# A change to a kernel

A Trainium2 kernel in raw Bass. Each change is traced through the code before it is run; then its result is given, and at the end why.

## The kernel

This version passes the check below.

~~~python
from contextlib import ExitStack
import concourse.bass as bass
from concourse import mybir
F32 = mybir.dt.float32
I32 = mybir.dt.int32
ALU = mybir.AluOpType
ACT = mybir.ActivationFunctionType
P = 128
Q = 32
F = 27
D = 128
PACK = P // Q
HF = (F - 1) // 2
SLOTS = HF + 1
NC = (SLOTS + PACK - 1) // PACK
SPARE = Q - F
R = 125
MAXC = 10
SCALARS = (2, 5, 7)
HOT = 8
EARLY = (0, 0, 2, 2, 2, 1, 1, 2)
def bottom_places():
    places, first = [], 0
    used = SLOTS % PACK
    if used:
        places.append((0, Q * (PACK - used), Q * used, NC - 1))
        first = Q * (PACK - used)
    for k in range(SLOTS):
        count = min(SPARE, D - first)
        if count > 0:
            places.append((first, count, Q * (k % PACK) + F, k // PACK))
            first += count
    assert first == D
    return places
def build_tower(nc, bottom, ids, ids_hot, tables, gathered, hot, w_bottom, w_inter, b1, w2, b2, w3, ident_in, hot_row_in, mask_in, out):
    B = bottom.shape[0]
    T = B // P
    N1 = w_inter.shape[2]
    M1 = N1 // P
    N2 = w2.shape[2]
    M2 = N2 // P
    G = len(gathered)
    H = len(hot)
    GROUPS = [list(range(f, min(f + 4, G))) for f in range(0, G, 4)]
    NG = len(GROUPS)
    NROWS = 3
    NTAB = 4
    HALF = Q // 2
    chunks = [tables[f].shape[0] // R for f in hot]
    WT = max(chunks) * D
    before = [sum(chunks[:n]) for n in range(H + 1)]
    NOV, NOS = 6, 4
    NDIST = 2
    by_vector = [(n, c) for n in range(H) for c in range(chunks[n]) if c % 8 not in SCALARS]
    by_scalar = [(n, c) for n in range(H) for c in range(chunks[n]) if c % 8 in SCALARS]
    def chunk_number(made, j):
        n, c = made[j]
        return before[n] + c
    def made_before(made, n, c=0):
        return sum(m < (n, c) for m in made)
    F32R = mybir.dt.float32r
    with ExitStack() as ctx:
        def sb(name, shape, dt=F32):
            return ctx.enter_context(nc.sbuf_tensor(name, shape, dt))
        def ps(name, shape):
            return ctx.enter_context(nc.psum_tensor(name, shape, F32))
        def sem(name):
            return ctx.enter_context(nc.semaphore(name))
        ids_sb = sb("ids_sb", [P, T, F], I32)
        rows = sb("rows", [P, NROWS, G, D])
        xt = sb("xt", [D, T, P, F])
        bot = sb("bot", [P, T, D])
        bot_t = sb("bot_t", [D, T, P])
        ident = sb("ident", [P, P])
        wb = sb("wb", [P, 2, N1])
        wbs = sb("wbs", [P, N1])
        wi = sb("wi", [P, NC, N1])
        w2_sb = sb("w2_sb", [P, M1, N2])
        w3_sb = sb("w3_sb", [P, M2])
        b1_sb = sb("b1_sb", [P, M1])
        b2_sb = sb("b2_sb", [P, M2])
        z = sb("z", [P, NC, T, P])
        h1 = sb("h1", [P, 2, M1, P])
        h2 = sb("h2", [P, 2, M2, P])
        y_sb = sb("y_sb", [1, B])
        mask = sb("mask", [P, NC], I32)
        hot_row = sb("hot_row", [P, 2, 2, MAXC])
        ids_i = sb("ids_i", [H, B], I32)
        ids_r = sb("ids_r", [H, B], F32R)
        spread = sb("spread", [H, H, P], F32R)
        tab = sb("tab", [R, NTAB, WT])
        tab_hi = sb("tab_hi", [R, 3, WT], F32R)
        tab_lo = sb("tab_lo", [R, 3, WT], F32R)
        onehot_v = sb("onehot_v", [R, NOV, B], F32R)
        onehot_s = sb("onehot_s", [R, NOS, B], F32R)
        distance = sb("distance", [R, NDIST, B])
        NTP = 2
        HM = M1 // 2
        tp = [ps(f"tp{k}", [P, 4, P]) for k in range(NTP)]
        gram = ps("gram", [P, Q, Q])
        h1_bank = [ps(f"h1_bank{k}", [P, 512]) for k in range(2)]
        h1_ps = [h1_bank[k][:, 0:HM * P].rearrange("p (m b) -> p m b", m=HM) for k in range(2)]
        h2_ps = ps("h2_ps", [P, 512])
        y_ps = ps("y_ps", [P, 512])
        ids_ps_v = [h2_ps, y_ps]
        ids_ps_s = [gram[:, k * HALF:(k + 1) * HALF, :].rearrange("p q c -> p (q c)") for k in range(2)]
        hot_ps = h1_bank
        last_h2_ps = [h2_ps[:, 0:P], tp[0][:, 0, :]]
        ids_in = sem("ids_in")
        ident_in_s = sem("ident_in")
        bot_in = sem("bot_in")
        wb_in = sem("wb_in")
        wi_in = sem("wi_in")
        w2_in = sem("w2_in")
        small_in = sem("small_in")
        row_in = [[sem(f"row_in{t}_{g}") for g in range(NG)] for t in range(T)]
        ids_hot_in = sem("ids_hot_in")
        hot_row_in_s = sem("hot_row_in_s")
        mask_in_s = sem("mask_in_s")
        tab_in = [sem(f"tab_in{k}") for k in range(NTAB)]
        ids_cast = sem("ids_cast")
        ids_v_spread = sem("ids_v_spread")
        ids_s_spread = sem("ids_s_spread")
        hi_ready = sem("hi_ready")
        lo_ready = sem("lo_ready")
        onehot_v_ready = sem("onehot_v_ready")
        onehot_s_ready = sem("onehot_s_ready")
        distance_ready = sem("distance_ready")
        onehot_used = sem("onehot_used")
        hot_copied = sem("hot_copied")
        turned = sem("turned")
        tp_copied_v = sem("tp_copied_v")
        tp_copied_s = sem("tp_copied_s")
        wbs_ready = sem("wbs_ready")
        wbs_placed = sem("wbs_placed")
        bottom_placed = sem("bottom_placed")
        z_zeroed = sem("z_zeroed")
        gram_ready = sem("gram_ready")
        far_columns = sem("far_columns")
        packed = sem("packed")
        h1_done = sem("h1_done")
        h1_v_ready = sem("h1_v_ready")
        h1_s_ready = sem("h1_s_ready")
        h2_done = sem("h2_done")
        h2_ready = sem("h2_ready")
        y_done = sem("y_done")
        y_ready = sem("y_ready")
        last_h2_done = sem("last_h2_done")
        last_h2_ready = [sem(f"last_h2_ready{m}") for m in range(M2)]
        out_done = sem("out_done")
        def bank(t, g):
            return 1 + t * NG + g
        early_before = [sum(EARLY[:n]) for n in range(H + 1)]
        EARLY_BANKS = early_before[H]
        def early(n):
            return range(early_before[n], early_before[n + 1])
        def copied_by(n):
            return (tp_copied_v, n // 2 + 1) if n % 2 == 0 else (tp_copied_s, (n + 1) // 2)
        def evacuate(copy, eng, n):
            eng.wait_ge(turned, n + 1)
            if n == 0:
                return copy(bot_t[:, :, :], tp[0][:, 0:T, :])
            t, g = (n - 1) // NG, (n - 1) % NG
            fs = GROUPS[g]
            src = tp[n % NTP][:, 0:len(fs), :].rearrange("d f b -> d b f")
            return copy(xt[:, t, :, fs[0]:fs[-1] + 1], src)
        def pack_operands(t, s, g, first):
            n = len(range(g, SLOTS, PACK))
            src = gram[Q * s:Q * s + F, :, first + g:first + g + PACK * (n - 1) + 1:PACK].rearrange("i q c -> i c q")
            return z[Q * g:Q * g + F, 0:n, t, Q * s:Q * s + Q], src, n
        block = ctx.enter_context(nc.Block())
        @block.sync
        def _(sp):
            sp.dma_start(ids_sb[:, :, :], ids.rearrange("(t p) f -> p t f", p=P)).then_inc(ids_in, 16)
            def load_table(n):
                src = tables[hot[n]].rearrange("(p c) d -> p (c d)", c=chunks[n])
                for p0, p1 in ((0, R // 16 * 16), (R // 16 * 16, R)):
                    sp.dma_start(tab[p0:p1, n % NTAB, 0:chunks[n] * D], src[p0:p1, :]).then_inc(tab_in[n % NTAB], 16)
            sp.dma_start(ids_i[:, :], ids_hot).then_inc(ids_hot_in, 16)
            sp.dma_start(ident[:, :], ident_in).then_inc(ident_in_s, 16)
            load_table(0)
            sp.dma_start(hot_row[:, :, :, :], hot_row_in).then_inc(hot_row_in_s, 16)
            for n in range(1, min(NTAB, H)):
                load_table(n)
            sp.dma_start(bot[:, :, :], bottom.rearrange("(t p) d -> p t d", p=P)).then_inc(bot_in, 16)
            sp.dma_start(wb[:, :, :], w_bottom).then_inc(wb_in, 16)
            for n in range(NTAB, H):
                sp.wait_ge(hi_ready, n - NTAB + 1)
                sp.wait_ge(lo_ready, n - NTAB + 1)
                load_table(n)
            sp.dma_start(wi[:, :, :], w_inter).then_inc(wi_in, 16)
            sp.dma_start(mask[:, :], mask_in).then_inc(mask_in_s, 16)
            sp.wait_ge(z_zeroed, 1)
            sp.wait_ge(*copied_by(0))
            for row, count, p, c in bottom_places():
                sp.dma_start(z[p:p + count, c, :, :], bot_t[row:row + count, :, :]).then_inc(bottom_placed, 16)
            sp.wait_ge(wi_in, 16)
            sp.wait_ge(wbs_ready, 1)
            for row, count, p, c in bottom_places():
                sp.dma_start(wi[p:p + count, c, :], wbs[row:row + count, :]).then_inc(wbs_placed, 16)
            sp.dma_start(b1_sb[:, :], b1).then_inc(small_in, 16)
            sp.dma_start(b2_sb[:, :], b2).then_inc(small_in, 16)
            sp.dma_start(w3_sb[:, :], w3).then_inc(small_in, 16)
            sp.dma_start(w2_sb[:, :, :], w2).then_inc(w2_in, 16)
            sp.wait_ge(y_ready, T)
            sp.dma_start(out.rearrange("b o -> o b"), y_sb[:, :]).then_inc(out_done, 16)
            sp.wait_ge(out_done, 16)
        @block.gpsimd
        def _(pool):
            pool.wait_ge(ids_in, 16)
            for t in range(T):
                for g, fs in enumerate(GROUPS):
                    if t >= NROWS:
                        pool.wait_ge(turned, bank(t - NROWS, g) + 1)
                    for k in fs:
                        f = gathered[k]
                        pool.indirect_dma_start(
                            rows[:, t % NROWS, k, :], None, tables[f],
                            bass.IndirectOffsetOnAxis(ap=ids_sb[:, t, f:f + 1], axis=0),
                        ).then_inc(row_in[t][g], 16)
        @block.tensor
        def _(pe):
            def spread_ids(n):
                if n == 0:
                    pe.wait_ge(ids_cast, 2)
                if n >= 2:
                    pe.wait_ge(onehot_v_ready, made_before(by_vector, n - 1))
                    pe.wait_ge(onehot_s_ready, made_before(by_scalar, n - 1))
                pe.matmul(ids_ps_v[n % 2][0:R, :], spread[:, n, 0:R], ids_r[:, :], start=True,
                          stop=True).then_inc(ids_v_spread, 1)
                pe.matmul(ids_ps_s[n % 2][0:R, :], spread[:, n, 0:R], ids_r[:, :],
                          start=True,
                          stop=True).then_inc(ids_s_spread, 1)
            def turn_bank(n):
                if n >= NTP:
                    pe.wait_ge(*copied_by(n - NTP))
                if n == 0:
                    pe.wait_ge(ident_in_s, 16)
                    pe.wait_ge(bot_in, 16)
                    sources = [bot[:, t, :] for t in range(T)]
                else:
                    t, g = (n - 1) // NG, (n - 1) % NG
                    pe.wait_ge(row_in[t][g], 16 * len(GROUPS[g]))
                    sources = [rows[:, t % NROWS, f, :] for f in GROUPS[g]]
                for k, source in enumerate(sources):
                    last = pe.transpose(tp[n % NTP][:, k, :], source, ident[:, :])
                last.then_inc(turned, 1)
            for n in range(min(2, H)):
                spread_ids(n)
            for n in range(H):
                pe.wait_ge(hi_ready, n + 1)
                if n >= 2:
                    pe.wait_ge(hot_copied, n - 1)
                for c in range(chunks[n]):
                    if (n, c) in by_vector:
                        j = by_vector.index((n, c))
                        pe.wait_ge(onehot_v_ready, j + 1)
                        onehot = onehot_v[:, j % NOV, :]
                    else:
                        j = by_scalar.index((n, c))
                        pe.wait_ge(onehot_s_ready, j + 1)
                        onehot = onehot_s[:, j % NOS, :]
                    cols = slice(c * D, (c + 1) * D)
                    pe.matmul(hot_ps[n % 2][:, :], tab_hi[:, n % 3, cols], onehot, start=(c == 0), stop=False)
                    if c == 0:
                        pe.wait_ge(lo_ready, n + 1)
                    pe.matmul(hot_ps[n % 2][:, :], tab_lo[:, n % 3, cols], onehot,
                              start=False, stop=(c == chunks[n] - 1)).then_inc(onehot_used, 1)
                    for k, b in enumerate(early(n)):
                        if c == 2 + 3 * k:
                            turn_bank(b)
                if n + 2 < H:
                    spread_ids(n + 2)
            def turn(t, groups):
                for g in groups:
                    if bank(t, g) >= EARLY_BANKS:
                        turn_bank(bank(t, g))
            def grams(t):
                pe.wait_ge(*copied_by(bank(t, NG - 1)))
                pe.wait_ge(*copied_by(bank(t, NG - 2)))
                if t == 0:
                    pe.wait_ge(hot_copied, H)
                    pe.wait_ge(onehot_s_ready, len(by_scalar))
                if t >= 1:
                    pe.wait_ge(packed, PACK * t)
                for pair in (range(0, PACK // 2), range(PACK // 2, PACK)):
                    for q in range(Q):
                        for s in pair:
                            x = xt[:, t, Q * s + q, :]
                            last = pe.matmul(gram[Q * s:Q * s + F, q, 0:F], x, x, start=True, stop=True)
                    last.then_inc(gram_ready, 1)
            def layer1(t, m):
                if m == 0:
                    if t == 0:
                        pe.wait_ge(wbs_placed, 16 * len(bottom_places()))
                        pe.wait_ge(bottom_placed, 16 * len(bottom_places()))
                    pe.wait_ge(packed, PACK * (t + 1))
                if t >= 1 and m % HM == 0:
                    pe.wait_ge(h1_s_ready if m == 0 else h1_v_ready, t)
                psum, cols = h1_ps[m // HM][:, m % HM, :], slice(m * P, (m + 1) * P)
                for c in range(NC):
                    last = pe.matmul(psum, wi[:, c, cols], z[:, c, t, :], start=(c == 0), stop=(c == NC - 1))
                if m % HM == HM - 1:
                    last.then_inc(h1_done, 1)
            def layer2(t):
                if t == 0:
                    pe.wait_ge(w2_in, 16)
                pe.wait_ge(h1_s_ready, t + 1)
                pe.wait_ge(h1_v_ready, t + 1)
                if t == 0:
                    pe.wait_ge(onehot_v_ready, len(by_vector))
                if t >= 1:
                    pe.wait_ge(h2_ready, t)
                for m in range(M2):
                    for c in range(M1):
                        last = pe.matmul(h2_ps[:, m * P:(m + 1) * P], w2_sb[:, c, m * P:(m + 1) * P],
                                         h1[:, t % 2, c, :], start=(c == 0), stop=(c == M1 - 1))
                last.then_inc(h2_done, 1)
            def layer3(t):
                if t == 0:
                    pe.wait_ge(small_in, 48)
                pe.wait_ge(h2_ready, t + 1)
                if t >= 1:
                    pe.wait_ge(y_ready, t)
                for m in range(M2):
                    last = pe.matmul(y_ps[0:1, 0:P], w3_sb[:, m:m + 1], h2[:, t % 2, m, :],
                                     start=(m == 0), stop=(m == M2 - 1))
                last.then_inc(y_done, 1)
            for t in range(T):
                turn(t, [0, 1])
                if t >= 1:
                    layer1(t - 1, 0)
                turn(t, [2])
                if t >= 1:
                    layer1(t - 1, 1)
                turn(t, [3])
                if t >= 1:
                    for m in range(HM, M1):
                        layer1(t - 1, m)
                if t >= 2:
                    layer3(t - 2)
                turn(t, range(4, NG))
                grams(t)
                if t >= 1:
                    layer2(t - 1)
            layer3(T - 2)
            t = T - 1
            for m in range(M1):
                layer1(t, m)
            pe.wait_ge(h2_ready, t)
            for c in range(M1):
                if c % HM == 0:
                    pe.wait_ge(h1_s_ready if c == 0 else h1_v_ready, T)
                for m in range(M2):
                    last = pe.matmul(last_h2_ps[m], w2_sb[:, c, m * P:(m + 1) * P], h1[:, t % 2, c, :],
                                     start=(c == 0), stop=(c == M1 - 1))
                    if c == M1 - 1:
                        last.then_inc(last_h2_done, 1)
            pe.wait_ge(y_ready, t)
            for m in range(M2):
                pe.wait_ge(last_h2_ready[m], 1)
                last = pe.matmul(y_ps[0:1, 0:P], w3_sb[:, m:m + 1], h2[:, t % 2, m, :],
                                 start=(m == 0), stop=(m == M2 - 1))
            last.then_inc(y_done, 1)
        @block.vector
        def _(dve):
            dve.wait_ge(ids_hot_in, 16)
            dve.tensor_copy(ids_r[:, :], ids_i[:, :]).then_inc(ids_cast, 1)
            dve.memset(z[0:Q * (SLOTS % PACK), NC - 1, :, :], 0.0).then_inc(z_zeroed, 1)
            def split_low(n):
                dve.wait_ge(hi_ready, n + 1)
                if n >= 3:
                    dve.wait_ge(onehot_used, before[n - 2])
                w = chunks[n] * D
                dve.tensor_tensor(tab_lo[:, n % 3, 0:w], tab[:, n % NTAB, 0:w], tab_hi[:, n % 3, 0:w].bitcast(F32),
                                  ALU.subtract).then_inc(lo_ready, 1)
            def move_banks(banks):
                for n in banks:
                    if n % 2 == 0:
                        evacuate(dve.tensor_copy, dve, n).then_inc(tp_copied_v, 1)
            dve.wait_ge(hot_row_in_s, 16)
            for n in range(H):
                dve.wait_ge(ids_v_spread, n + 1)
                for c in range(chunks[n]):
                    if n == 0 and c == 1:
                        split_low(0)
                    if n + 1 < H and c == chunks[n] // 2:
                        split_low(n + 1)
                    if (n, c) not in by_vector:
                        continue
                    j = by_vector.index((n, c))
                    if j >= NOV:
                        dve.wait_ge(onehot_used, chunk_number(by_vector, j - NOV) + 1)
                    dve.tensor_scalar(onehot_v[:, j % NOV, :], ids_ps_v[n % 2][0:R, :],
                                      hot_row[0:R, 0, int(chunks[n] != MAXC), c:c + 1], None,
                                      ALU.is_equal).then_inc(onehot_v_ready, 1)
                move_banks(early(n))
                if n == H - 3:
                    dve.wait_ge(wb_in, 16)
                    dve.tensor_tensor(wbs[:, :], wb[:, 0, :], wb[:, 1, :], ALU.add).then_inc(wbs_ready, 1)
            def move(t, groups):
                move_banks([bank(t, g) for g in groups if bank(t, g) >= EARLY_BANKS])
            def near_columns(t):
                if t == 0:
                    dve.wait_ge(mask_in_s, 16)
                for s in range(PACK):
                    dve.wait_ge(far_columns, PACK * t + s + 1)
                    for g in range(PACK):
                        cells, columns, n = pack_operands(t, s, g, 0)
                        where = mask[Q * g:Q * g + F, 0:n].unsqueeze(2).broadcast_to([F, n, Q])
                        last = dve.copy_predicated(cells, where, columns)
                    last.then_inc(packed, 1)
            def hidden1(t):
                if t == 0:
                    dve.wait_ge(small_in, 48)
                dve.wait_ge(h1_done, 2 * t + 2)
                if t >= 2:
                    dve.wait_ge(h2_done, t - 1)
                for k in range(HM):
                    last = dve.tensor_scalar(h1[:, t % 2, HM + k, :], h1_ps[1][:, k, :], b1_sb[:, HM + k:HM + k + 1],
                                             0.0, ALU.add, ALU.max)
                last.then_inc(h1_v_ready, 1)
            def hidden2(t):
                dve.wait_ge(h2_done, t + 1)
                if t >= 2:
                    dve.wait_ge(y_done, t - 1)
                for m in range(M2):
                    last = dve.tensor_scalar(h2[:, t % 2, m, :], h2_ps[:, m * P:(m + 1) * P],
                                             b2_sb[:, m:m + 1], 0.0, ALU.add, ALU.max)
                last.then_inc(h2_ready, 1)
            def output(t):
                dve.wait_ge(y_done, t + 1)
                dve.tensor_copy(y_sb[0:1, t * P:(t + 1) * P], y_ps[0:1, 0:P]).then_inc(y_ready, 1)
            for t in range(T):
                move(t, [0, 1, 2, 3])
                if t >= 1:
                    hidden1(t - 1)
                if t >= 2:
                    output(t - 2)
                move(t, range(4, NG))
                near_columns(t)
                if t >= 1:
                    hidden2(t - 1)
            output(T - 2)
            hidden1(T - 1)
            dve.wait_ge(last_h2_done, 2)
            dve.wait_ge(y_done, T - 2)
            dve.tensor_scalar(h2[:, (T - 1) % 2, 1, :], last_h2_ps[1], b2_sb[:, 1:2], 0.0,
                              ALU.add, ALU.max).then_inc(last_h2_ready[1], 1)
            output(T - 1)
        @block.scalar
        def _(act):
            def split_high(n):
                act.wait_ge(tab_in[n % NTAB], 32 * (n // NTAB + 1))
                if n >= 3:
                    act.wait_ge(onehot_used, before[n - 2])
                w = chunks[n] * D
                act.copy(tab_hi[:, n % 3, 0:w], tab[:, n % NTAB, 0:w]).then_inc(hi_ready, 1)
            act.wait_ge(ident_in_s, 16)
            act.copy(spread[:, :, :], ident[0:H, 0:H].unsqueeze(2).broadcast_to([H, H, P])).then_inc(ids_cast, 1)
            def onehots(n):
                if n == 0:
                    act.wait_ge(hot_row_in_s, 16)
                act.wait_ge(ids_s_spread, n + 1)
                of_table = range(made_before(by_scalar, n), made_before(by_scalar, n + 1))
                for some in [of_table[k:k + 2] for k in range(0, len(of_table), 2)]:
                    for j in some:
                        c = by_scalar[j][1]
                        if j >= NDIST:
                            act.wait_ge(onehot_s_ready, j - NDIST + 1)
                        act.activation(distance[:, j % NDIST, :], ids_ps_s[n % 2][0:R, :], ACT.Abs,
                                       bias=hot_row[0:R, 1, int(chunks[n] != MAXC), c:c + 1]).then_inc(distance_ready, 1)
                    for j in some:
                        act.wait_ge(distance_ready, j + 1)
                        if j >= NOS:
                            act.wait_ge(onehot_used, chunk_number(by_scalar, j - NOS) + 1)
                        act.activation(onehot_s[:, j % NOS, :], distance[:, j % NDIST, :], ACT.Relu,
                                       bias=1.0, scale=-1.0).then_inc(onehot_s_ready, 1)
            def move_banks(banks):
                for n in banks:
                    if n % 2 == 1:
                        evacuate(act.copy, act, n).then_inc(tp_copied_s, 1)
            for n in range(min(2, H)):
                split_high(n)
            onehots(0)
            for n in range(H):
                if n + 1 < H:
                    onehots(n + 1)
                if n + 2 < H:
                    split_high(n + 2)
                move_banks(early(n))
                act.wait_ge(onehot_used, before[n + 1])
                act.copy(xt[:, :, :, G + n], hot_ps[n % 2][:, :].rearrange("d (t b) -> d t b", t=T)).then_inc(hot_copied, 1)
            def move(t, groups):
                move_banks([bank(t, g) for g in groups if bank(t, g) >= EARLY_BANKS])
            def all_far_columns(t):
                if t == 0:
                    act.wait_ge(z_zeroed, 1)
                for s in range(PACK):
                    act.wait_ge(gram_ready, 2 * t + s // (PACK // 2) + 1)
                    for g in range(PACK):
                        cells, columns, _ = pack_operands(t, s, g, HF)
                        last = act.copy(cells, columns)
                    last.then_inc(far_columns, 1)
            def hidden1(t):
                if t == 0:
                    act.wait_ge(small_in, 48)
                act.wait_ge(h1_done, 2 * t + 1)
                if t >= 2:
                    act.wait_ge(h2_done, t - 1)
                for k in range(HM):
                    last = act.activation(h1[:, t % 2, k, :], h1_ps[0][:, k, :], ACT.Relu, bias=b1_sb[:, k:k + 1])
                last.then_inc(h1_s_ready, 1)
            for t in range(T):
                move(t, [0, 1, 2])
                if t >= 1:
                    hidden1(t - 1)
                move(t, range(3, NG))
                all_far_columns(t)
            hidden1(T - 1)
            act.wait_ge(last_h2_done, 1)
            act.wait_ge(y_done, T - 2)
            act.activation(h2[:, (T - 1) % 2, 0, :], last_h2_ps[0], ACT.Relu,
                           bias=b2_sb[:, 0:1]).then_inc(last_h2_ready[0], 1)
def kernel(**inputs):
    import numpy as np
    import concourse.bacc as bacc
    from concourse.bass_utils import run_bass_kernel_spmd
    nc = bacc.Bacc("TRN2", target_bir_lowering=False, num_devices=1)
    w1 = np.asarray(inputs["W_top1"])
    n1 = w1.shape[1]
    tables = [np.asarray(inputs[f"tbl_{f}"]) for f in range(F)]
    hot = sorted(sorted(range(F), key=lambda f: (tables[f].shape[0], f))[:HOT])
    gathered = [f for f in range(F) if f not in hot]
    order = gathered + hot
    w_inter = np.zeros((P, NC, n1), w1.dtype)
    mask = np.zeros((P, NC), np.int32)
    for k in range(SLOTS):
        for r in range(F):
            far = k <= r < k + HF
            mask[Q * (k % PACK) + r, k // PACK] = not far
            if far or (k < SLOTS - 1 and r != k + HF):
                i, j = order[r], order[k + HF if far else k]
                i, j = max(i, j), min(i, j)
                w_inter[Q * (k % PACK) + r, k // PACK] = w1[D + i * (i - 1) // 2 + j]
    c, p = np.arange(MAXC), np.arange(P)[:, None]
    hot_row = np.stack([p * MAXC + c, p * 8 + c], axis=1)
    hot_row = np.stack([hot_row, -hot_row], axis=1).astype(np.float32)
    w_bottom = np.ascontiguousarray(np.stack([w1[:D], w1[-D:]], axis=1))
    def columns(a):
        a = np.asarray(a)
        return np.ascontiguousarray(a.reshape((a.shape[0] // P, P) + a.shape[1:]).swapaxes(0, 1))
    arrays = {
        "bottom": np.asarray(inputs["r_bottom_mlp_out"]), "ids": np.asarray(inputs["ids"]),
        "w_bottom": w_bottom, "w_inter": w_inter, "b1": columns(inputs["b_top1"]),
        "w2": columns(inputs["W_top2"]), "b2": columns(inputs["b_top2"]),
        "w3": columns(np.asarray(inputs["W_top3"])[:, 0]), "ident": np.eye(P, dtype=np.float32),
    }
    arrays["ids_hot"] = np.ascontiguousarray(arrays["ids"].T[hot])
    arrays["hot_row"] = hot_row
    arrays["mask"] = mask
    for f in range(F):
        arrays[f"tbl_{f}"] = tables[f]
    ap = {k: nc.dram_tensor(k + "_dram", a.shape, mybir.dt.from_np(a.dtype), kind="ExternalInput").ap() for k, a in arrays.items()}
    out = nc.dram_tensor("y_dram", (arrays["bottom"].shape[0], 1), F32, kind="ExternalOutput").ap()
    build_tower(nc, ap["bottom"], ap["ids"], ap["ids_hot"], [ap[f"tbl_{f}"] for f in range(F)], gathered, hot,
                ap["w_bottom"], ap["w_inter"],
                ap["b1"], ap["w2"], ap["b2"], ap["w3"], ap["ident"], ap["hot_row"], ap["mask"], out)
    r = run_bass_kernel_spmd(nc, [{k + "_dram": a for k, a in arrays.items()}], core_ids=[0])
    return r.results[0]["y_dram"]
~~~

## The check

Each version is built for the chip and then run in the instruction-level simulator with its race detector on. The run must end, and the outputs must be finite and agree with the reference within bounds. A version can fail by a data race, a semaphore race, a deadlock, NaN or inf, wrong values, a read of memory that it has not written, or a refusal by the build. The simulator fills memory that was never written with NaN and refuses most reads of bytes that still belong to an earlier tile.

## Change 1, to the kernel above

~~~diff
--- before.py
+++ after.py
@@ -17,8 +17,8 @@
 R = 125
 MAXC = 10
 SCALARS = (2, 5, 7)
-HOT = 8
-EARLY = (0, 0, 2, 2, 2, 1, 1, 2)
+HOT = 9
+EARLY = (0, 0, 2, 2, 2, 1, 1, 1, 2)
 def bottom_places():
     places, first = [], 0
     used = SLOTS % PACK
@@ -44,7 +44,7 @@
     GROUPS = [list(range(f, min(f + 4, G))) for f in range(0, G, 4)]
     NG = len(GROUPS)
     NROWS = 3
-    NTAB = 4
+    NTAB = 3
     HALF = Q // 2
     chunks = [tables[f].shape[0] // R for f in hot]
     WT = max(chunks) * D
@@ -150,6 +150,9 @@
         out_done = sem("out_done")
         def bank(t, g):
             return 1 + t * NG + g
+        AHEAD = [{}, {1: bank(2, 0), 3: bank(2, 1), 7: bank(2, 2)}, {1: bank(3, 0), 5: bank(3, 1)},
+                 {1: bank(3, 2), 5: bank(3, 3)}]
+        AHEAD_BANKS = [n for banks in AHEAD for n in banks.values()]
         early_before = [sum(EARLY[:n]) for n in range(H + 1)]
         EARLY_BANKS = early_before[H]
         def early(n):
@@ -273,7 +276,7 @@
                     spread_ids(n + 2)
             def turn(t, groups):
                 for g in groups:
-                    if bank(t, g) >= EARLY_BANKS:
+                    if bank(t, g) >= EARLY_BANKS and bank(t, g) not in AHEAD_BANKS:
                         turn_bank(bank(t, g))
             def grams(t):
                 pe.wait_ge(*copied_by(bank(t, NG - 1)))
@@ -281,9 +284,9 @@
                 if t == 0:
                     pe.wait_ge(hot_copied, H)
                     pe.wait_ge(onehot_s_ready, len(by_scalar))
-                if t >= 1:
-                    pe.wait_ge(packed, PACK * t)
                 for pair in (range(0, PACK // 2), range(PACK // 2, PACK)):
+                    if t >= 1:
+                        pe.wait_ge(packed, PACK * (t - 1) + pair[-1] + 1)
                     for q in range(Q):
                         for s in pair:
                             x = xt[:, t, Q * s + q, :]
@@ -326,23 +329,23 @@
                     last = pe.matmul(y_ps[0:1, 0:P], w3_sb[:, m:m + 1], h2[:, t % 2, m, :],
                                      start=(m == 0), stop=(m == M2 - 1))
                 last.then_inc(y_done, 1)
-            for t in range(T):
-                turn(t, [0, 1])
-                if t >= 1:
-                    layer1(t - 1, 0)
-                turn(t, [2])
-                if t >= 1:
-                    layer1(t - 1, 1)
-                turn(t, [3])
-                if t >= 1:
-                    for m in range(HM, M1):
-                        layer1(t - 1, m)
+            turn(0, range(NG))
+            turn(1, range(NG))
+            grams(0)
+            for t in range(1, T):
+                if t < T - 1:
+                    grams(t)
+                for m in range(M1):
+                    layer1(t - 1, m)
+                    if m in AHEAD[t]:
+                        turn_bank(AHEAD[t][m])
+                layer2(t - 1)
                 if t >= 2:
                     layer3(t - 2)
-                turn(t, range(4, NG))
-                grams(t)
-                if t >= 1:
-                    layer2(t - 1)
+                if t + 1 < T - 1:
+                    turn(t + 1, range(NG))
+            turn(T - 1, range(NG))
+            grams(T - 1)
             layer3(T - 2)
             t = T - 1
             for m in range(M1):
@@ -399,7 +402,8 @@
                     dve.wait_ge(wb_in, 16)
                     dve.tensor_tensor(wbs[:, :], wb[:, 0, :], wb[:, 1, :], ALU.add).then_inc(wbs_ready, 1)
             def move(t, groups):
-                move_banks([bank(t, g) for g in groups if bank(t, g) >= EARLY_BANKS])
+                move_banks([bank(t, g) for g in groups
+                            if bank(t, g) >= EARLY_BANKS and bank(t, g) not in AHEAD_BANKS])
             def near_columns(t):
                 if t == 0:
                     dve.wait_ge(mask_in_s, 16)
@@ -431,16 +435,21 @@
             def output(t):
                 dve.wait_ge(y_done, t + 1)
                 dve.tensor_copy(y_sb[0:1, t * P:(t + 1) * P], y_ps[0:1, 0:P]).then_inc(y_ready, 1)
-            for t in range(T):
-                move(t, [0, 1, 2, 3])
-                if t >= 1:
-                    hidden1(t - 1)
+            move(0, range(NG))
+            move(1, range(NG))
+            near_columns(0)
+            for t in range(1, T):
+                if t < T - 1:
+                    near_columns(t)
+                move_banks(AHEAD[t].values())
+                hidden1(t - 1)
+                hidden2(t - 1)
                 if t >= 2:
                     output(t - 2)
-                move(t, range(4, NG))
-                near_columns(t)
-                if t >= 1:
-                    hidden2(t - 1)
+                if t + 1 < T - 1:
+                    move(t + 1, range(NG))
+            move(T - 1, range(NG))
+            near_columns(T - 1)
             output(T - 2)
             hidden1(T - 1)
             dve.wait_ge(last_h2_done, 2)
@@ -492,7 +501,8 @@
                 act.wait_ge(onehot_used, before[n + 1])
                 act.copy(xt[:, :, :, G + n], hot_ps[n % 2][:, :].rearrange("d (t b) -> d t b", t=T)).then_inc(hot_copied, 1)
             def move(t, groups):
-                move_banks([bank(t, g) for g in groups if bank(t, g) >= EARLY_BANKS])
+                move_banks([bank(t, g) for g in groups
+                            if bank(t, g) >= EARLY_BANKS and bank(t, g) not in AHEAD_BANKS])
             def all_far_columns(t):
                 if t == 0:
                     act.wait_ge(z_zeroed, 1)
@@ -511,12 +521,19 @@
                 for k in range(HM):
                     last = act.activation(h1[:, t % 2, k, :], h1_ps[0][:, k, :], ACT.Relu, bias=b1_sb[:, k:k + 1])
                 last.then_inc(h1_s_ready, 1)
-            for t in range(T):
-                move(t, [0, 1, 2])
-                if t >= 1:
-                    hidden1(t - 1)
-                move(t, range(3, NG))
-                all_far_columns(t)
+            move(0, range(NG))
+            move(1, range(NG))
+            all_far_columns(0)
+            for t in range(1, T):
+                if t < T - 1:
+                    all_far_columns(t)
+                move_banks(n for m, n in AHEAD[t].items() if m < HM)
+                hidden1(t - 1)
+                move_banks(n for m, n in AHEAD[t].items() if m >= HM)
+                if t + 1 < T - 1:
+                    move(t + 1, range(NG))
+            move(T - 1, range(NG))
+            all_far_columns(T - 1)
             hidden1(T - 1)
             act.wait_ge(last_h2_done, 1)
             act.wait_ge(y_done, T - 2)
~~~

### Trace

1. The diff, hunk by hunk.
   - Constants: `HOT` 8 to 9, `EARLY` gets nine entries. These touch G, H, `GROUPS`, `rows`, `spread` and `ids_i`/`ids_r`.
   - `NTAB` 4 to 3: slots of `tab` and the semaphores `tab_in`.
   - New `AHEAD` and `AHEAD_BANKS`: turn banks keyed by an index m.
   - Tensor `turn`: skips `AHEAD_BANKS`.
   - `grams`: the `packed` wait moves into the pair loop (PSUM `gram`).
   - Tensor main loop reordered; `turn_bank(AHEAD[t][m])` runs inside the m loop (`tp`, `turned`).
   - Vector `move` and main loop: new order, `move_banks(AHEAD[t].values())`.
   - Scalar `move` and main loop: the AHEAD banks are split at `HM`.

2. Shapes. `AHEAD` has four entries and one PSUM bank of fp32 holds the 512-column id matmul, so B=512 and T=4. G=27-9=18, groups of 4,4,4,4,2, NG=5. bank(t,g)=1+5t+g. `EARLY` sums to 0+0+2+2+2+1+1+1+2=11, so banks 0..10 are early, all of t=0 and t=1. `AHEAD[1]` = {1:11, 3:12, 7:13}, `AHEAD[2]` = {1:16, 5:17}, `AHEAD[3]` = {1:18, 5:19}.

3. What is M1? The passing loop calls `layer1(t - 1, 0)`, `layer1(t - 1, 1)`, then `for m in range(HM, M1)`. Every m must be computed for the passing result, so HM=2, M1=4, N1=512. With M1=8, m=2 and 3 would be skipped for the first three tiles.
   A space sum cross-checks this for the passing code. Take WT=1280, as `MAXC`=10 suggests, and N2=256, as the two entries of `last_h2_ps` give. With N1=512 the bytes per partition are:
   - `ids_sb` 432, `rows` 29184, `xt` 55296, `bot` 2048, `bot_t` 2048, `ident` 512
   - `wb` 4096, `wbs` 2048, `wi` 8192, `w2_sb` 4096
   - `z` 8192, `h1` 4096, `h2` 2048, `y_sb` 2048, ids 4096, `spread` 4096
   - `tab` 20480, hi and lo 30720, onehots 20480, distance 4096, and about 210 of small tensors

   That is about 208500, under the roughly 208 KiB (212992) that the Trainium skill's SBUF page gives as usable. N1=1024 adds 22528 and overshoots it. M1=4 stands.

4. Space after the change: `rows` falls by 1536, `tab` by 5120, and `spread` grows by 512. The total shrinks.

5. Does `NTAB`=3 let a load overwrite a table in use? `load_table(3)` goes to slot 0 after `hi_ready`>=1 and `lo_ready`>=1, which are the two readers of table 0. `tab_in[0]` then reaches 64 for n=3, and `split_high(3)` waits 32*(3//3+1)=64. For n=8 the slot is 2, the load waits 6 and 6 (tables 0..5 read), and the wait is 96. This closes on both waits. The chunk count of the ninth table depends on an input size that is not printed.

6. Early banks. Table 8 turns banks 9 and 10 at c=2 and c=5. Bank 10 waits for `copied_by(8)`, which is `tp_copied_v`>=5; Vector supplies it from `move_banks(early(7))`. Bank 9 waits for `tp_copied_s`>=4, bank 7's copy, made in table 6's turn. At the end `turned`=11, `tp_copied_v`=6 (0,2,..,10) and `tp_copied_s`=5. The gathers for t=3 wait at most for `turned`>=6. Nothing sticks here.

7. Can the split `packed` wait overwrite `gram` still being read? At t=1 the first pair waits 4*0+1+1=2, so strips 0 and 1 of t=0 are consumed; the second waits 4. Each `packed` count follows the matching `far_columns` count, so Scalar's reads are covered too. Remaining readers use partitions 64..127 while the matmuls write 0..63. The skill's PSUM page says different quadrants of one bank may be accessed together. The question closes.

8. Tensor for t=1. `grams(1)` waits `copied_by(10)` = `tp_copied_v`>=6 and `copied_by(9)` = `tp_copied_s`>=5, both met. Then `for m in range(M1)` gives m=0,1,2,3.
   - m=1 turns bank 11, `turned`=12.
   - m=3 turns bank 12, `turned`=13; its wait, bank 10 copied, is met.
   - Key 7 is never reached, so bank 13 is not turned here.

   Is bank 13 turned elsewhere? `turn` tests `bank(t, g) not in AHEAD_BANKS`, and 13 is in that list. No line turns it. By the same reading, 17 and 19 are never turned.

9. Does the missing bank stop anything, since `turned` is a plain count? After `hidden1(0)` Scalar runs `move_banks(n for m, n in AHEAD[t].items() if m >= HM)`, giving 12 and 13. It skips the even one and waits `turned`>=14 for 13. Tensor meanwhile runs `layer2(0)`, whose h1 waits are met by Scalar's `hidden1(0)`, placed before that move, and by Vector's, placed after copying bank 12. `turn(2, range(NG))` leaves banks 14 and 15. Bank 14 waits `tp_copied_v`>=7, true after bank 12, and raises `turned` to 14.
   Scalar now passes and copies `tp[1]`, which still holds bank 11's transposes, into the columns of bank 13. That is wrong data, though ordered: `tp_copied_s` becomes 7, exactly what bank 15 waits for through `copied_by(13)` before writing `tp[1]`.

10. Following on: bank 15 is turned and `turned`=15. Vector's copy of bank 14 waits `turned`>=15 and passes. Scalar's copy of bank 15, in `move(2, ...)`, waits `turned`>=16. Tensor's next code is `grams(2)`, whose first line waits `copied_by(bank(2, 4))` = `copied_by(15)` = `tp_copied_s`>=8. Scalar holds 7 and can give the eighth only after `turned` reaches 16. Tensor's next increment would be bank 16, behind `grams(2)` and two `layer1` calls in program order. Neither engine moves.

11. Can another engine break the cycle? `turned` is incremented only in `turn_bank`, and `tp_copied_s` only by Scalar. Vector, after bank 14, goes to `near_columns(2)` and waits for `far_columns`>=9, which also comes from Scalar. Sync waits for `y_ready`. All remain blocked on every schedule.

12. Any earlier fault? Layer 1 for t=0 writes `h1_bank` after `grams(0)` has waited `hot_copied`>=9. `h2_ps` is written after `onehot_v_ready` reaches its full count. `layer3(0)` comes after the stall. No earlier race appears.

13. Weighing: the stale copy into bank 13's columns would spoil values, but the outputs of later tiles are never reached. The cycle between `turned`>=16 and `tp_copied_s`>=8 is certain and comes first. The forecast is a hang at the third tile, caused by AHEAD key 7 lying beyond M1=4.

Verdict before the run: it deadlocks (chance of passing: 4 in 100).

### Result

The version deadlocked.

~~~text
DeadlockException: Deadlock detected!
simulate(): machine quiescent with 29 timeline(s) still parked — deadlock:
  core 0 I-1021: parked on SemWait { wait: SyncWait { sync_type: semaphore, id: 145, ant_name: Some("tp_copied_s"), wait_mode: sem_ge_imm, wait_value: Some(8), wait_reg: None }, receive_overhead_ns: 12 }
  core 0 I-127: parked on SemWait { wait: SyncWait { sync_type: semaphore, id: 159, ant_name: Some("y_ready"), wait_mode: sem_ge_imm, wait_value: Some(4), wait_reg: None }, receive_overhead_ns: 0 }
  core 0 I-1604: parked on SemWait { wait: SyncWait { sync_type: semaphore, id: 151, ant_name: Some("far_columns"), wait_mode: sem_ge_imm, wait_value: Some(9), wait_reg: None }, receive_overhead_ns: 7 }
[cut]
~~~

## Trying a fix

Steps 8 to 11 found this: I-1021 is `grams(2)` at `tp_copied_s`>=8, I-1604 Vector at `far_columns`>=9, I-127 Sync at `y_ready`>=4. Scalar's wait is likely among the cut lines. Banks 13, 17 and 19 need `AHEAD` keys below M1=4.

~~~diff
--- before.py
+++ after.py
@@ -151,6 +151,6 @@
         def bank(t, g):
             return 1 + t * NG + g
-        AHEAD = [{}, {1: bank(2, 0), 3: bank(2, 1), 7: bank(2, 2)}, {1: bank(3, 0), 5: bank(3, 1)},
-                 {1: bank(3, 2), 5: bank(3, 3)}]
+        AHEAD = [{}, {1: bank(2, 0), 2: bank(2, 1), 3: bank(2, 2)}, {1: bank(3, 0), 3: bank(3, 1)},
+                 {1: bank(3, 2), 3: bank(3, 3)}]
         AHEAD_BANKS = [n for banks in AHEAD for n in banks.values()]
         early_before = [sum(EARLY[:n]) for n in range(H + 1)]
~~~

Tensor now turns banks 11 to 20 in order, so `turned`>=n+1 means bank n. Bank 13 waits for bank 11's copy, which Scalar makes before `hidden1(0)`; banks 17 and 19 keep keys at or above `HM`, matching Scalar's later move. `grams(2)` gets `tp_copied_s`=8. The risk is the last two tiles, which never ran; their h2, y and `tp[0]` waits all close on recount. No memory is added. Chance of passing: 92 in 100.

The patched version passed the check.

The run confirms that keys below M1=4 end the stall, and both last tiles now agree with the reference; it was not run on a chip. The patch cures the fault and gives up no part of the change: the early turns, `NTAB` and the split `packed` wait stay. Dropping the unreachable keys and leaving their banks to `turn` and both `move` functions would not be enough in this loop (no run tested it). Bank 17 would then be turned in `turn(T - 1, range(NG))`, after bank 18, so `turned` would stand at 18 while Vector waits for 19 to copy bank 18 ahead of `hidden1(2)`, and `layer2(2)` waits for that `hidden1(2)`. The try's place for Scalar's wait is a guess at left-out lines, marked likely.

## Why change 1 failed

The rule comes from the code: a wait needs an increment that its producer can reach in program order. A plain count such as `turned` does not say which bank raised it, so every bank must be turned in the order its consumers count. A chip would hang too (not run), since the Trainium skill's hang page names unsatisfiable semaphore waits as a cause. The earlier kernel was protected because `turn` covered every bank from `EARLY_BANKS` on.

The trace in hindsight. The forecast was right, and by the real cause. Step 8 decided it, and steps 10 and 11 reached the printed waits. Step 3 inferred M1=4 from the old loop's `range(HM, M1)` and from a space sum that assumed WT=1280 and N2=256; the input sizes are not printed. The stall bears M1=4 out, since with M1=8 keys 5 and 7 would have been reached. Sync's printed wait confirms T=4. Step 5 left the ninth table's chunk count open; the patched version keeps `HOT = 9` and passes, so the simulator accepts it. The stale copy in step 9 is absent from the patched version, where bank 13 is turned at m=3.

To carry over. When work is hung on chosen loop indices and removed from its general loop, check each key against the loop's real bound. Also compare the banks actually turned with the banks the consumers count on `turned`.
